# Extra filler matmuls on the tensor engine around tile 1's transpose and layers, targeting spare columns of `ps_x`

A Trainium2 kernel in raw Bass, reviewed for correctness before it was run.

## The reference

~~~python
import numpy as np
import jax
import jax.numpy as jnp
def _softmax(x, axis=-1):
    return jax.nn.softmax(x, axis=axis)
def _gelu(x):
    return jax.nn.gelu(x, approximate=True)
def _silu(x):
    return jax.nn.silu(x)
def _sigmoid(x):
    return jax.nn.sigmoid(x)
def _layernorm(x, axis=-1, eps=1e-05):
    m = jnp.mean(x, axis=axis, keepdims=True)
    v = jnp.var(x, axis=axis, keepdims=True)
    return (x - m) / jnp.sqrt(v + eps)
def _scatter_add(tgt, idx, src, axis=0):
    return tgt.at[idx].add(src)
def _segment_sum(src, seg, n):
    return jax.ops.segment_sum(src, seg, n)
kernel_name = 'mk_rec_standalone_d1_rec_r8_ae1365'
def setup_inputs(seed: int=0):
    np.random.seed(seed)
    _w = jnp.asarray
    def _rec_inputs():
        import jax
        import jax.numpy as jnp
        _rk = jax.random.key(seed)
        r_interactions = jnp.stack([jax.random.randint(jax.random.fold_in(jax.random.fold_in(_rk, 1), 0), (2048,), 1, 9997, jnp.int32), jax.random.randint(jax.random.fold_in(jax.random.fold_in(_rk, 1), 1), (2048,), 7, 1250, jnp.int32)], axis=1)
        return r_interactions
    r_interactions = _rec_inputs()
    def _L0_rec_setup():
        import jax, jax.numpy as jnp
        import numpy as np
        NUM_USERS = 12500
        NUM_ITEMS = 1250
        USER_DIM = 32
        ITEM_DIM = 32
        H1 = 128
        H2 = 128
        BATCH = 512
        key = jax.random.key(seed)
        ks = jax.random.split(key, 10)
        interactions = jax.random.randint(ks[0], (BATCH, 2), 0, NUM_ITEMS, dtype=jnp.int64)
        users_emb_w = jax.random.normal(ks[1], (NUM_USERS, USER_DIM), dtype=jnp.float32)
        items_emb_w = jax.random.normal(ks[2], (NUM_ITEMS, ITEM_DIM), dtype=jnp.float32)
        d_in = USER_DIM + ITEM_DIM
        w1 = jax.random.normal(ks[3], (H1, d_in), dtype=jnp.float32) / np.sqrt(d_in)
        b1 = jnp.zeros((H1,), dtype=jnp.float32)
        w2 = jax.random.normal(ks[4], (H2, H1), dtype=jnp.float32) / np.sqrt(H1)
        b2 = jnp.zeros((H2,), dtype=jnp.float32)
        head_in = NUM_ITEMS + H2
        w_head = jax.random.normal(ks[5], (NUM_ITEMS, head_in), dtype=jnp.float32) / np.sqrt(head_in)
        b_head = jnp.zeros((NUM_ITEMS,), dtype=jnp.float32)
        return {'interactions': interactions, 'users_emb_w': users_emb_w, 'items_emb_w': items_emb_w, 'w1': w1, 'b1': b1, 'w2': w2, 'b2': b2, 'w_head': w_head, 'b_head': b_head}
    _L0_rec_all = _L0_rec_setup()
    _L0_rec_in = {k: v for k, v in _L0_rec_all.items() if k in ('users_emb_w', 'items_emb_w', 'w1', 'b1', 'w2', 'b2', 'w_head', 'b_head')}
    del _L0_rec_all
    return {'r_interactions': r_interactions, 'L0_rec_users_emb_w': _L0_rec_in['users_emb_w'], 'L0_rec_items_emb_w': _L0_rec_in['items_emb_w'], 'L0_rec_w1': _L0_rec_in['w1'], 'L0_rec_b1': _L0_rec_in['b1'], 'L0_rec_w2': _L0_rec_in['w2'], 'L0_rec_b2': _L0_rec_in['b2'], 'L0_rec_w_head': _L0_rec_in['w_head'], 'L0_rec_b_head': _L0_rec_in['b_head']}
def reference(r_interactions, L0_rec_users_emb_w, L0_rec_items_emb_w, L0_rec_w1, L0_rec_b1, L0_rec_w2, L0_rec_b2, L0_rec_w_head, L0_rec_b_head):
    import jax
    import jax.numpy as jnp
    def _L0_rec_ref(interactions, users_emb_w, items_emb_w, w1, b1, w2, b2, w_head, b_head):
        import jax, jax.numpy as jnp
        import numpy as np
        NUM_USERS = 12500
        NUM_ITEMS = 1250
        USER_DIM = 32
        ITEM_DIM = 32
        H1 = 128
        H2 = 128
        BATCH = 512
        users = interactions[:, 0]
        items = interactions[:, 1]
        all_embed = jnp.concatenate([users_emb_w[users], items_emb_w[items]], axis=1)
        h = jax.nn.relu(all_embed @ w1.T + b1)
        h = jax.nn.relu(h @ w2.T + b2)
        cross = jax.nn.one_hot(items, NUM_ITEMS, dtype=h.dtype)
        head_in = jnp.concatenate([cross, h], axis=1)
        return jax.nn.sigmoid(head_in @ w_head.T + b_head)
    y = _L0_rec_ref(r_interactions, L0_rec_users_emb_w, L0_rec_items_emb_w, L0_rec_w1, L0_rec_b1, L0_rec_w2, L0_rec_b2, L0_rec_w_head, L0_rec_b_head)
    return y
_drawn_inputs = setup_inputs
def setup_inputs(seed=0):
    import zlib
    import numpy as np
    out = dict(_drawn_inputs(seed))
    spreads = {'L0_rec_b1': (0.0, 0.8), 'L0_rec_b2': (0.0, 0.762), 'L0_rec_b_head': (0.0, 0.1)}
    factors = {}
    for name, (base, spread) in spreads.items():
        noise = np.random.default_rng([zlib.crc32(name.encode()), seed]).standard_normal(out[name].shape)
        drawn = base * np.exp(spread * noise) if base else spread * noise
        out[name] = jnp.asarray(drawn.astype(out[name].dtype))
    for name, factor in factors.items():
        out[name] = (out[name] * factor).astype(out[name].dtype)
    return out
~~~

## The kernel before

This version passed the check below.

~~~python
from contextlib import ExitStack
import concourse.bass as bass
from concourse import mybir
P = 128
BANK = 512
SLOTS = 2
IN_FLIGHT = 4
LEAD = 5
EARLY = 6
WARM = 3
WARM_SHORT = (4, 3)
HALVED = tuple(range(1, 14))
STORED_WHOLE = (9, 10, 11)
ITEM_FIRST = 2
ALU = mybir.AluOpType
ACT = mybir.ActivationFunctionType
F32 = mybir.dt.float32
F32R = mybir.dt.float32r
I32 = mybir.dt.int32
def rec_head_kernel(nc, pairs, user_rows, item_rows, w1T, b1, w2T, b2, w_hiddenT, b_head, out):
    B = pairs.shape[0]
    UD = user_rows.shape[1]
    K1, H1 = w1T.shape
    H2, N = w_hiddenT.shape
    ID = K1 - UD
    ITEM_ROW = ID + N
    ROW = UD + ITEM_ROW
    TILES = B // P
    LAST = TILES - 1
    LO_ROW = 32
    chunks = [(c, min(BANK, N - c)) for c in range(0, N, BANK)]
    halves = [(0, N // 2), (N // 2, N - N // 2)]
    BANKS = len(chunks)
    parts = [halves if t in HALVED else chunks for t in range(TILES)]
    stores = [[(0, N)] if t in STORED_WHOLE else parts[t] for t in range(TILES)]
    def parts_until(t):
        return sum(len(p) for p in parts[:t + 1])
    def banks_until(t):
        return sum(BANKS for u in range(t + 1) if u not in HALVED)
    assert B % P == 0 and H1 == P and H2 == P and 2 * K1 == P and item_rows.shape[1] == ITEM_ROW
    assert TILES > IN_FLIGHT and LAST % 2 == 1 and EARLY % SLOTS == 0
    assert all(parts_until(t) == 2 * t + 3 for t in range(LAST - 1))
    pairs_v = pairs.rearrange("(p t) c -> p (t c)", p=P)
    out_v = out.rearrange("(p t) n -> p (t n)", p=P)
    bias_v = b_head.rearrange("(a n) -> a n", a=1)
    with ExitStack() as ctx:
        def sb(name, shape, dt):
            return ctx.enter_context(nc.sbuf_tensor(name, shape, dt))
        def psum(name, shape, dt):
            return ctx.enter_context(nc.psum_tensor(name, shape, dt))
        def sem(name):
            return ctx.enter_context(nc.semaphore(name))
        rows = sb("rows", [P, TILES * ROW], F32)
        idx = sb("idx", [P, TILES * 2], I32)
        ident = sb("ident", [P, P], F32)
        w1T_f = sb("w1T_f", [2 * K1, H1], F32)
        w1T_hi = sb("w1T_hi", [2 * K1, H1], F32R)
        w1T_lo = sb("w1T_lo", [2 * K1, H1], F32R)
        w2T_sb = sb("w2T_sb", [H1, H2], F32)
        b12_rows = sb("b12_rows", [2, P], F32)
        b12_sb = sb("b12_sb", [P, 2], F32)
        w_hid_f = sb("w_hid_f", [H2, N], F32)
        w_hid_hi = sb("w_hid_hi", [H2, N], F32R)
        w_hid_lo = sb("w_hid_lo", [H2, N], F32R)
        bias_f = sb("bias_f", [LO_ROW + 1, N], F32)
        bias_hi = sb("bias_hi", [LO_ROW + 1, N], F32R)
        bias_parts = sb("bias_parts", [P, N], F32R)
        bias_sel = sb("bias_sel", [P, P], F32R)
        warm = sb("warm", [P, 1], F32)
        warm_pe = sb("warm_pe", [P, BANK], F32)
        emb = sb("emb", [P, 2 * K1], F32)
        embT = sb("embT", [2 * K1, P], F32R)
        h1T = sb("h1T", [H1, P], F32)
        h2T_f = sb("h2T_f", [H2, P], F32)
        h2T_hi = [sb(f"h2T_hi{s}", [H2, P], F32R) for s in range(SLOTS)]
        h2T_lo = [sb(f"h2T_lo{s}", [H2, P], F32R) for s in range(SLOTS)]
        acc = [psum(f"acc{s}", [P, BANKS * BANK], F32) for s in range(SLOTS)]
        ps_x = psum("ps_x", [P, BANK], F32)
        ps_h = psum("ps_h", [P, BANK], F32)
        s_idx = sem("s_idx")
        s_w1 = sem("s_w1")
        s_w2 = sem("s_w2")
        s_b12 = sem("s_b12")
        s_b12_T = sem("s_b12_T")
        s_b12_sb = sem("s_b12_sb")
        s_hidden = sem("s_hidden")
        s_bhead = sem("s_bhead")
        s_rows = [sem(f"s_rows{t}") for t in range(TILES)]
        s_zero = sem("s_zero")
        s_ident = sem("s_ident")
        s_const = sem("s_const")
        s_warm_pe = sem("s_warm_pe")
        s_hid_hi = sem("s_hid_hi")
        s_hid_f = sem("s_hid_f")
        s_hid_lo = sem("s_hid_lo")
        s_bias_hi = sem("s_bias_hi")
        s_bias_hi_row = sem("s_bias_hi_row")
        s_bias_lo_row = sem("s_bias_lo_row")
        s_w1_parts = sem("s_w1_parts")
        s_emb_hi = sem("s_emb_hi")
        s_emb = sem("s_emb")
        s_xT = sem("s_xT")
        s_embT = sem("s_embT")
        s_l1 = sem("s_l1")
        s_h1 = sem("s_h1")
        s_l2 = sem("s_l2")
        s_h2_hi = sem("s_h2_hi")
        s_h2 = sem("s_h2")
        s_h2_lo = sem("s_h2_lo")
        s_acc = sem("s_acc")
        s_sum = sem("s_sum")
        s_prob = sem("s_prob")
        s_out = sem("s_out")
        s_bank_acc = sem("s_bank_acc")
        def second_layer(t):
            return (ps_x if t == 0 else ps_h)[:, P:2 * P]
        def embedding(t):
            return rows[:, t * ROW:t * ROW + K1]
        def logits(t, c=0, n=N):
            return rows[:, t * ROW + K1 + c:t * ROW + K1 + c + n]
        block = ctx.enter_context(nc.Block())
        @block.sync
        def _(sp):
            sp.dma_start(idx[:], pairs_v).then_inc(s_idx, 16)
            sp.dma_start(w_hid_f[:], w_hiddenT).then_inc(s_hidden, 16)
            for half in range(2):
                sp.dma_start(w1T_f[half * K1:(half + 1) * K1, :], w1T).then_inc(s_w1, 16)
            sp.dma_start(w2T_sb[:], w2T).then_inc(s_w2, 16)
            for t in range(TILES):
                for i, (c, n) in enumerate(stores[t][:-1] if t == LAST else stores[t]):
                    sp.wait_ge(s_prob, parts_until(t) if t in STORED_WHOLE else parts_until(t - 1) + i + 1)
                    sp.dma_start(out_v[:, t * N + c:t * N + c + n], logits(t, c, n)).then_inc(s_out, 16)
            sp.wait_ge(s_out, 16 * sum(len(s) for s in stores))
        @block.gpsimd
        def _(pool):
            pool.wait_ge(s_zero, 1)
            nc.gpsimd.affine_select(out=ident[:], in_=ident[:], compare_op=ALU.not_equal, fill=1.0, base=0,
                                    pattern=[[-1, P]], channel_multiplier=1).then_inc(s_ident, 1)
            pool.wait_ge(s_idx, 16)
            def item_gather(t):
                if t >= LEAD:
                    pool.wait_ge(s_embT, t - LEAD + 1)
                elif t >= IN_FLIGHT:
                    pool.wait_ge(s_rows[t - IN_FLIGHT], 32)
                at = t * ROW
                nc.gpsimd.indirect_dma_start(
                    out=rows[:, at + UD:at + ROW], out_offset=None, in_=item_rows,
                    in_offset=bass.IndirectOffsetOnAxis(ap=idx[:, 2 * t + 1:2 * t + 2], axis=0),
                ).then_inc(s_rows[t], 16)
            def user_gather(t):
                at = t * ROW
                nc.gpsimd.indirect_dma_start(
                    out=rows[:, at:at + UD], out_offset=None, in_=user_rows,
                    in_offset=bass.IndirectOffsetOnAxis(ap=idx[:, 2 * t:2 * t + 1], axis=0),
                ).then_inc(s_rows[t], 16)
            for t in range(TILES):
                if t < ITEM_FIRST:
                    item_gather(t)
                if t + 1 >= ITEM_FIRST and t < LAST:
                    item_gather(t + 1)
                user_gather(t)
        @block.vector
        def _(dve):
            nc.vector.memset(ident[:], 0.0).then_inc(s_zero, 1)
            nc.vector.memset(warm_pe[:], 0.0).then_inc(s_warm_pe, 1)
            nc.vector.memset(warm[:], 0.0).then_inc(s_const, 1)
            nc.vector.memset(bias_sel[:].bitcast(F32), 0.0).then_inc(s_const, 1)
            nc.vector.memset(bias_parts[:].bitcast(F32), 0.0).then_inc(s_const, 1)
            dve.wait_ge(s_const, 3)
            nc.vector.memset(bias_sel[0:1, :].bitcast(F32), 1.0).then_inc(s_const, 1)
            nc.vector.memset(bias_sel[LO_ROW:LO_ROW + 1, :].bitcast(F32), 1.0).then_inc(s_const, 1)
            dve.wait_ge(s_bhead, 32)
            nc.vector.tensor_copy(bias_hi[LO_ROW:LO_ROW + 1, :], bias_f[LO_ROW:LO_ROW + 1, :]).then_inc(s_bias_hi, 1)
            dve.wait_ge(s_bias_hi, 1)
            nc.vector.tensor_tensor(bias_parts[LO_ROW:LO_ROW + 1, :], bias_f[LO_ROW:LO_ROW + 1, :],
                                    bias_hi[LO_ROW:LO_ROW + 1, :].bitcast(F32),
                                    ALU.subtract).then_inc(s_bias_lo_row, 1)
            dve.wait_ge(s_b12_T, 1)
            nc.vector.tensor_copy(b12_sb[:], ps_h[:, 0:2]).then_inc(s_b12_sb, 1)
            dve.wait_ge(s_w1, 32)
            nc.vector.tensor_copy(w1T_hi[:], w1T_f[:]).then_inc(s_w1_parts, 1)
            dve.wait_ge(s_w1_parts, 1)
            nc.vector.tensor_tensor(w1T_lo[:], w1T_f[:], w1T_hi[:].bitcast(F32), ALU.subtract).then_inc(s_w1_parts, 1)
            def split_hidden(i):
                c, n = chunks[i]
                dve.wait_ge(s_hid_hi, i + 1)
                dve.wait_ge(s_hid_f, i + 1)
                nc.vector.tensor_tensor(w_hid_lo[:, c:c + n], acc[1][:, c:c + n], w_hid_hi[:, c:c + n].bitcast(F32),
                                        ALU.subtract).then_inc(s_hid_lo, 1)
            def split_emb(t):
                dve.wait_ge(s_rows[t], 32)
                if t >= 1:
                    dve.wait_ge(s_xT, t)
                nc.vector.tensor_copy(emb[:, 0:K1].bitcast(F32R), embedding(t)).then_inc(s_emb_hi, 1)
                dve.wait_ge(s_emb_hi, t + 1)
                nc.vector.tensor_tensor(emb[:, K1:2 * K1], embedding(t), emb[:, 0:K1], ALU.subtract).then_inc(s_emb, 1)
            def copy_embT(t):
                dve.wait_ge(s_xT, t + 1)
                nc.vector.tensor_copy(embT[:], ps_x[:, 0:P]).then_inc(s_embT, 1)
            def split_h2(t):
                dve.wait_ge(s_h2, t + 1)
                nc.vector.tensor_tensor(h2T_lo[t % SLOTS][:], h2T_f[:], h2T_hi[t % SLOTS][:].bitcast(F32),
                                        ALU.subtract).then_inc(s_h2_lo, 1)
            def add_rows(t):
                for i in range(len(parts[t])):
                    add_part(t, i)
            def add_part(t, i):
                c, n = parts[t][i]
                if t in HALVED:
                    dve.wait_ge(s_acc, t)
                else:
                    dve.wait_ge(s_bank_acc, banks_until(t - 1) + i + 1)
                nc.vector.tensor_tensor(logits(t, c, n), acc[t % SLOTS][:, c:c + n], logits(t, c, n),
                                        ALU.add).then_inc(s_sum, 1)
            split_hidden(0)
            split_emb(0)
            copy_embT(0)
            split_hidden(1)
            split_hidden(2)
            split_h2(0)
            add_part(0, 0)
            split_emb(1)
            add_part(0, 1)
            copy_embT(1)
            add_part(0, 2)
            split_emb(2)
            copy_embT(2)
            split_h2(1)
            split_emb(3)
            copy_embT(3)
            for t in range(2, EARLY):
                add_part(t - 1, 0)
                split_h2(t)
                add_part(t - 1, 1)
                split_emb(t + 2)
                copy_embT(t + 2)
            for t in range(EARLY, LAST - 1):
                add_part(t - 1, 0)
                split_h2(t)
                split_emb(t + 2)
                add_part(t - 1, 1)
                copy_embT(t + 2)
            add_part(LAST - 2, 0)
            split_h2(LAST - 1)
            add_part(LAST - 2, 1)
            split_h2(LAST)
            add_rows(LAST - 1)
            add_rows(LAST)
        @block.scalar
        def _(act):
            act.dma_start(bias_f[LO_ROW:LO_ROW + 1, :], bias_v).then_inc(s_bhead, 16)
            act.dma_start(bias_f[0:1, :], bias_v).then_inc(s_bhead, 16)
            act.dma_start(b12_rows[0:1, :], b1.rearrange("(a p) -> a p", a=1)).then_inc(s_b12, 16)
            act.dma_start(b12_rows[1:2, :], b2.rearrange("(a p) -> a p", a=1)).then_inc(s_b12, 16)
            act.wait_ge(s_const, 1)
            nc.scalar.activation(warm[:], warm[:], ACT.Sigmoid)
            act.wait_ge(s_const, 3)
            act.wait_ge(s_bhead, 32)
            nc.scalar.activation(bias_parts[0:1, :], bias_f[0:1, :], ACT.Copy).then_inc(s_bias_hi_row, 1)
            act.wait_ge(s_hidden, 16)
            for c, n in chunks:
                nc.scalar.activation(w_hid_hi[:, c:c + n], w_hid_f[:, c:c + n], ACT.Copy).then_inc(s_hid_hi, 1)
                nc.scalar.activation(acc[1][:, c:c + n], w_hid_f[:, c:c + n], ACT.Copy).then_inc(s_hid_f, 1)
            def relu_1(t):
                act.wait_ge(s_l1, t + 1)
                nc.scalar.activation(h1T[:], ps_h[:, 0:P], ACT.Relu, bias=b12_sb[:, 0:1]).then_inc(s_h1, 1)
            def relu_2(t):
                act.wait_ge(s_l2, t + 1)
                nc.scalar.activation(h2T_hi[t % SLOTS][:], second_layer(t), ACT.Relu,
                                     bias=b12_sb[:, 1:2]).then_inc(s_h2_hi, 1)
                if t >= 1:
                    act.wait_ge(s_h2_lo, t)
                nc.scalar.activation(h2T_f[:], second_layer(t), ACT.Relu, bias=b12_sb[:, 1:2]).then_inc(s_h2, 1)
            def sigmoid(t, i):
                c, n = parts[t][i]
                act.wait_ge(s_sum, parts_until(t - 1) + i + 1)
                nc.scalar.activation(logits(t, c, n), logits(t, c, n), ACT.Sigmoid).then_inc(s_prob, 1)
            act.wait_ge(s_b12_sb, 1)
            relu_1(0)
            relu_2(0)
            sigmoid(0, 0)
            sigmoid(0, 1)
            relu_1(1)
            sigmoid(0, 2)
            relu_2(1)
            relu_1(2)
            relu_2(2)
            for t in range(2, LAST):
                relu_1(t + 1)
                sigmoid(t - 1, 0)
                relu_2(t + 1)
                sigmoid(t - 1, 1)
            for t in range(LAST - 1, TILES):
                for i in range(len(parts[t])):
                    sigmoid(t, i)
            c, n = parts[LAST][-1]
            act.wait_ge(s_prob, parts_until(LAST))
            act.dma_start(out_v[:, LAST * N + c:LAST * N + c + n], logits(LAST, c, n)).then_inc(s_out, 16)
        @block.tensor
        def _(pe):
            def transpose(t):
                pe.wait_ge(s_emb, t + 1)
                nc.tensor.transpose(ps_x[:, 0:P], emb[:], ident[:]).then_inc(s_xT, 1)
            def layer_1(t):
                pe.wait_ge(s_embT, t + 1)
                nc.tensor.matmul(ps_h[:, 0:P], w1T_hi[:], embT[:], start=True, stop=False)
                nc.tensor.matmul(ps_h[:, 0:P], w1T_lo[:], embT[:], start=False, stop=True).then_inc(s_l1, 1)
            def next_layer_1(t):
                pe.wait_ge(s_h2, t)
                layer_1(t)
            def layer_2(t, sums=second_layer(1)):
                pe.wait_ge(s_h1, t + 1)
                nc.tensor.matmul(sums, w2T_sb[:], h1T[:], start=True, stop=True).then_inc(s_l2, 1)
            def one_pass(s, h, w, first, end, banks=chunks):
                for c, n in banks:
                    last = nc.tensor.matmul(acc[s][:, c:c + n], h, w[:, c:c + n], start=first, stop=end)
                return last
            def bias_pass(t, banks=chunks):
                if t == 1:
                    pe.wait_ge(s_hid_lo, BANKS)
                one_pass(t, bias_sel[:], bias_parts, True, False, banks)
            def hi_pass(t, s):
                pe.wait_ge(s_h2_hi, t + 1)
                one_pass(s, h2T_hi[s][:], w_hid_hi, False, False)
            def hi_lo_pass(s):
                one_pass(s, h2T_hi[s][:], w_hid_lo, False, False)
            def lo_pass(t, s):
                pe.wait_ge(s_h2_lo, t + 1)
                one_pass(s, h2T_lo[s][:], w_hid_hi, False, True).then_inc(s_acc, 1)
            def bank_bias(t, i):
                s = t % SLOTS
                c, n = chunks[i]
                pe.wait_ge(s_sum, parts_until(t - SLOTS))
                nc.tensor.matmul(acc[s][:, c:c + n], bias_sel[:], bias_parts[:, c:c + n], start=True, stop=False)
            def bank_hi(t, i):
                s = t % SLOTS
                c, n = chunks[i]
                pe.wait_ge(s_h2_hi, t + 1)
                nc.tensor.matmul(acc[s][:, c:c + n], h2T_hi[s][:], w_hid_hi[:, c:c + n], start=False, stop=False)
                if t == 0:
                    pe.wait_ge(s_hid_lo, i + 1)
                nc.tensor.matmul(acc[s][:, c:c + n], h2T_hi[s][:], w_hid_lo[:, c:c + n], start=False, stop=False)
            def bank_lo(t, i):
                s = t % SLOTS
                c, n = chunks[i]
                pe.wait_ge(s_h2_lo, t + 1)
                nc.tensor.matmul(acc[s][:, c:c + n], h2T_lo[s][:], w_hid_hi[:, c:c + n],
                                 start=False, stop=True).then_inc(s_bank_acc, 1)
            def bank_head(t, i):
                if t >= SLOTS:
                    bank_bias(t, i)
                bank_hi(t, i)
                bank_lo(t, i)
            def warm_up(count, cols):
                for _ in range(count):
                    nc.tensor.matmul(acc[0][:, 0:cols], warm_pe[:, 0:P], warm_pe[:, 0:cols], start=True, stop=True)
            pe.wait_ge(s_warm_pe, 1)
            warm_up(WARM, BANK)
            pe.wait_ge(s_ident, 1)
            pe.wait_ge(s_b12, 32)
            nc.tensor.transpose(ps_h[:, 0:2], b12_rows[:], ident[0:2, 0:2]).then_inc(s_b12_T, 1)
            for bank, count in enumerate(WARM_SHORT):
                pe.wait_ge(s_hid_hi, bank + 1)
                warm_up(count, P)
            transpose(0)
            warm_up(3, P)
            pe.wait_ge(s_w1_parts, 2)
            layer_1(0)
            pe.wait_ge(s_const, 5)
            pe.wait_ge(s_bias_hi_row, 1)
            pe.wait_ge(s_bias_lo_row, 1)
            bias_pass(0)
            pe.wait_ge(s_w2, 16)
            layer_2(0, second_layer(0))
            bias_pass(1)
            bank_hi(0, 0)
            bank_hi(0, 1)
            bank_lo(0, 0)
            bank_hi(0, 2)
            bank_lo(0, 1)
            bank_lo(0, 2)
            pe.wait_ge(s_h2, 1)
            transpose(1)
            layer_1(1)
            layer_2(1)
            pe.wait_ge(s_sum, parts_until(0))
            one_pass(0, bias_sel[:], bias_parts, True, False)
            transpose(2)
            hi_pass(1, 1)
            next_layer_1(2)
            hi_lo_pass(1)
            layer_2(2)
            transpose(3)
            lo_pass(1, 1)
            for t in range(2, EARLY):
                s = t % SLOTS
                if t > 2:
                    pe.wait_ge(s_sum, parts_until(t - SLOTS))
                    one_pass(s, bias_sel[:], bias_parts, True, False)
                next_layer_1(t + 1)
                hi_pass(t, s)
                hi_lo_pass(s)
                layer_2(t + 1)
                lo_pass(t, s)
                transpose(t + 2)
            with pe.Fori(EARLY // 2, LAST // 2) as i:
                for s in range(SLOTS):
                    t = 2 * i + s
                    pe.wait_ge(s_sum, 4 * i + (2 * s - 1))
                    one_pass(s, bias_sel[:], bias_parts, True, False)
                    next_layer_1(t + 1)
                    hi_pass(t, s)
                    hi_lo_pass(s)
                    layer_2(t + 1)
                    transpose(t + 2)
                    lo_pass(t, s)
            bank_bias(LAST - 1, 0)
            next_layer_1(LAST)
            bank_hi(LAST - 1, 0)
            layer_2(LAST)
            bank_lo(LAST - 1, 0)
            bank_head(LAST - 1, 1)
            bank_head(LAST - 1, 2)
            bank_head(LAST, 0)
            bank_head(LAST, 1)
            bank_head(LAST, 2)
def kernel(r_interactions, L0_rec_users_emb_w, L0_rec_items_emb_w, L0_rec_w1, L0_rec_b1, L0_rec_w2, L0_rec_b2,
           L0_rec_w_head, L0_rec_b_head):
    import numpy as np
    import concourse.bacc as bacc
    from concourse.bass_utils import run_bass_kernel_spmd
    n_items = L0_rec_w_head.shape[0]
    head = np.asarray(L0_rec_w_head)
    arrays = {
        "pairs": np.asarray(r_interactions),
        "user_rows": np.asarray(L0_rec_users_emb_w),
        "item_rows": np.concatenate([np.asarray(L0_rec_items_emb_w), head[:, :n_items].T], axis=1),
        "w1T": np.asarray(L0_rec_w1).T,
        "b1": np.asarray(L0_rec_b1),
        "w2T": np.asarray(L0_rec_w2).T,
        "b2": np.asarray(L0_rec_b2),
        "w_hiddenT": head[:, n_items:].T,
        "b_head": np.asarray(L0_rec_b_head),
    }
    arrays = {name: np.ascontiguousarray(a) for name, a in arrays.items()}
    nc = bacc.Bacc("TRN2", target_bir_lowering=False, num_devices=1)
    args = [nc.dram_tensor(name, a.shape, mybir.dt.from_np(a.dtype), kind="ExternalInput").ap()
            for name, a in arrays.items()]
    args.append(nc.dram_tensor("probs", (r_interactions.shape[0], n_items), F32, kind="ExternalOutput").ap())
    rec_head_kernel(nc, *args)
    r = run_bass_kernel_spmd(nc, [arrays], core_ids=[0])
    return r.results[0]["probs"]
~~~

## The change

The change keeps the tensor engine busy between tile 0's head and tile 1's small matmuls, where it would otherwise idle on semaphores and let its clock drop back. A helper, `stay_warm(count)`, issues 128-column matmuls of the zeroed `warm_pe` tile into columns 256 to 383 of `ps_x`, which nothing reads. It runs three times: before `transpose(1)`, before `layer_1(1)` and before `layer_2(1)`. No result should change.

~~~diff
--- before.py
+++ after.py
@@ -353,8 +353,11 @@
                 bank_lo(t, i)
             def warm_up(count, cols):
                 for _ in range(count):
                     nc.tensor.matmul(acc[0][:, 0:cols], warm_pe[:, 0:P], warm_pe[:, 0:cols], start=True, stop=True)
+            def stay_warm(count):
+                for _ in range(count):
+                    nc.tensor.matmul(ps_x[:, 2 * P:3 * P], warm_pe[:, 0:P], warm_pe[:, 0:P], start=True, stop=True)
             pe.wait_ge(s_warm_pe, 1)
             warm_up(WARM, BANK)
             pe.wait_ge(s_ident, 1)
             pe.wait_ge(s_b12, 32)
@@ -379,10 +382,13 @@
             bank_hi(0, 2)
             bank_lo(0, 1)
             bank_lo(0, 2)
             pe.wait_ge(s_h2, 1)
+            stay_warm(3)
             transpose(1)
+            stay_warm(4)
             layer_1(1)
+            stay_warm(3)
             layer_2(1)
             pe.wait_ge(s_sum, parts_until(0))
             one_pass(0, bias_sel[:], bias_parts, True, False)
             transpose(2)
~~~

## The check

The check is the build for the chip, then a run in the instruction-level simulator with its race detector on. The run must end, and the outputs must be finite and agree with the reference within bounds. The ways it can end:

A. it passes
B. a data race: two accesses to the same memory (SBUF, PSUM or DRAM) that nothing orders, a PSUM bank conflict among them
C. a semaphore race: a wait that different increments can meet, or an increment or clear that is not ordered with a wait and can change what the wait sees
D. deadlock or hang: instructions wait on each other for ever, whether the build finds the cycle, the simulator stops, or the run times out
E. NaN or inf turns up in an output or on the way
F. wrong values: finite, but they differ from the reference by more than the check allows
G. a read of memory that was never written or still holds another tile's data, or an access out of bounds
H. the build refuses the kernel: no space, an operand or instruction that the hardware rules do not allow, or a check of the builder such as low-precision accumulation
I. the chip stops the program with an error

## The review, before the run

The change adds only PE instructions and no semaphore operations. The question is what each group of filler matmuls may overlap in the bank it writes.

**PSUM layout.** `acc` takes two slots of three banks, and `ps_x` and `ps_h` take one bank each, so all 8 banks are in use. `ps_x` is `[P, BANK]` fp32, exactly one 2 KiB bank. It holds the transpose output in columns 0:128, tile 0's second layer in 128:256 and now the filler in 256:384. All three regions span all 128 partitions, so they share one bank in all four quadrants. The Trainium skill (PSUM page) says PE may not write a bank and quadrant while VectorE or ScalarE reads it, even at disjoint columns. Unused columns are therefore not enough.

The old code already respects this. `pe.wait_ge(s_h2, 1)` before `transpose(1)` separates a write of columns 0:128 from `relu_2(0)`'s reads of 128:256. `next_layer_1` does the same for `ps_h`.

**First group, `stay_warm(3)` before `transpose(1)`.** Earlier readers of `ps_x` are `copy_embT(0)` and the two activations of `relu_2(0)`. The first is finished because `layer_1(0)` waited for `s_embT >= 1`. The second is finished because `s_h2` is incremented by the later of its two activations. Safe.

**Second group, `stay_warm(4)` after `transpose(1)`.** This is the place that deserves the least trust.
- `transpose(1)` raises `s_xT` to 2.
- That releases DVE's `copy_embT(1)`: `dve.wait_ge(s_xT, t + 1)`, then `tensor_copy(embT[:], ps_x[:, 0:P])`.
- PE does not wait for that copy before the four filler matmuls. The wait for `s_embT >= 2` sits inside `layer_1(1)`, after them.
- DVE waits for nothing that follows the fillers either.

So four PE writes and one DVE read of the same bank and quadrants are unordered. Before the change PE went straight to the `s_embT` wait, and the bank was quiet during the copy.

Rough timing also makes the overlap likely. After `split_emb(1)` DVE runs `add_part(0, 1)`, 512 fp32 columns out of PSUM, about 0.66 µs. It then starts the copy. PE reaches `transpose(1)` at about the time `split_emb(1)` ends, delayed somewhat by the first filler group. It then streams four fp32 matmuls, a few hundred nanoseconds or more. The copy probably starts inside that stretch, and no semaphore prevents it.

**Third group, `stay_warm(3)` after `layer_1(1)`.** `layer_1(1)` has waited for `s_embT >= 2`, so the copy is over. The next reader, `copy_embT(2)`, needs `s_xT >= 3` from `transpose(2)`, which is later in PE order. ACT is reading `ps_h` for `relu_1(1)`, a different bank. Safe.

**Accumulation bits.** `start=True` clears the written bits of the whole `ps_x` bank. Its other writers are transposes and the single-matmul `layer_2(0)`, so no open group is lost. `layer_1` accumulates in `ps_h`, which the filler does not touch.

**Values and initialisation.** `warm_pe` is set to zero and `pe.wait_ge(s_warm_pe, 1)` precedes every use. Columns 256:384 are never read. In a simulator that keeps addresses exact, the copied columns 0:128 keep their values, so wrong numbers or NaN are unlikely to come first.

**Counts and deadlock.** No increments or waits are added. PE order around `s_h2`, `s_emb`, `s_embT`, `s_h1` and `s_sum` is unchanged, and the fillers only delay. No new cycle and no new semaphore ambiguity.

**Build rules.** A 128×128 fp32 stationary operand, 128 fp32 moving columns and an output inside one bank match the existing `warm_up(count, P)`. No PSUM allocation is added.

**Loop.** The `Fori` body and later tiles are untouched.

The one suspicion left open is the second group against `copy_embT(1)`, an unordered PE write and DVE read of one PSUM bank. An ordering through `s_embT >= 2` before those four matmuls, or a target bank with no active reader, would cure it.

Chances: A 5%, B 91%, C 1%, D 0.5%, E 0.5%, F 0.5%, G 0.5%, H 0.5%, I 0.5%.

Forecast: B.

## The result

The version failed with a data race.

~~~text
PsumBankConflict: PSUM bank conflict (core 0): DVE READ(ps_x) and the earlier PE WRITE(ps_x) both use PSUM bank 6, partitions 0-31, and nothing orders them: the earlier instruction is PE instruction #41 and engine DVE is only synchronized with PE instructions through #37. Two engines may not access one 2048-byte PSUM bank within the same 32-partition quadrant at the same time, reads included and whether or not their bytes overlap (here partitions 0-127 on PE and 0-127 on DVE): the bank is one single-ported RAM per partition and the hardware does not arbitrate. On trn2 the NEFF runs to completion and NRT reports TRAINIUM_NC_ERROR_TYPE_PSUM_COLLISION (NRT_EXEC_COMPLETED_WITH_ERR, code 1004), a colliding read can return corrupted data and a colliding Activation or DVE write is mostly dropped; measured for every pairing of a PE write, an Activation read or write and a DVE read or write in one block, clean across quadrants and across banks. Order the two with a semaphore wait, or put them on different banks. (neuron-cc's scheduler fences such pairs, in a pass concourse does not run; Tile serializes the accesses to each PSUM bank.)
Prior Instruction I-730 :  PE Matmult out=[dt.float32@ps_x_set+256:[[512, 128], [1, 128]]] in=[dt.float32@warm_pe_set:[[512, 128], [1, 128]], dt.float32@warm_pe_set:[[512, 128], [1, 128]]] start_tensor_calc=True stop_tensor_calc=True tile_size=(128, 128) tile_position=(0, 0) 
Current Instruction I-282 : DVE TensorCopy wait:S[s_xT]>=2 out=[dt.float32r@embT_set:[[128, 128], [1, 128]]] in=[dt.float32@ps_x_set:[[512, 128], [1, 128]]]  update:S[s_embT]++1
~~~

## The repair

A later version passed the same check. Against the failing version:

~~~diff
--- before.py
+++ after.py
@@ -356,7 +356,7 @@
                     nc.tensor.matmul(acc[0][:, 0:cols], warm_pe[:, 0:P], warm_pe[:, 0:cols], start=True, stop=True)
             def stay_warm(count):
                 for _ in range(count):
-                    nc.tensor.matmul(ps_x[:, 2 * P:3 * P], warm_pe[:, 0:P], warm_pe[:, 0:P], start=True, stop=True)
+                    nc.tensor.matmul(acc[1][:, 0:P], warm_pe[:, 0:P], warm_pe[:, 0:P], start=False, stop=False)
             pe.wait_ge(s_warm_pe, 1)
             warm_up(WARM, BANK)
             pe.wait_ge(s_ident, 1)
~~~

## Why

**Fault.** The failing version issues `stay_warm(4)` directly after `transpose(1)`. Each filler writes `ps_x[:, 2 * P:3 * P]` on all 128 partitions. `ps_x` is `[P, BANK]` fp32, which is one 2 KiB bank, so columns 256:384 share it with the transposed embedding in columns 0:128.

`transpose(1)` raises `s_xT` to 2. That is the one wait `copy_embT(1)` itself makes: `dve.wait_ge(s_xT, t + 1)` and then `nc.vector.tensor_copy(embT[:], ps_x[:, 0:P])`. PE's own wait for that copy, `pe.wait_ge(s_embT, t + 1)`, is inside `layer_1(1)`, after the four fillers. Nothing makes the fillers wait for the copy, or the copy wait for the fillers.

**The message, counted.** PE matmuls and transposes, numbered from 1 in code order:

- `warm_up(WARM, BANK)`: 1–3
- transpose of `b12_rows`: 4
- `WARM_SHORT` groups, 4 and 3: 5–11
- `transpose(0)`: 12
- `warm_up(3, P)`: 13–15
- `layer_1(0)`: 16–17
- `bias_pass(0)`: 18–20
- `layer_2(0, second_layer(0))`: 21
- `bias_pass(1)`: 22–24
- three `bank_hi` (two matmuls each) and three `bank_lo`: 25–33
- `stay_warm(3)`: 34–36
- `transpose(1)`: 37
- `stay_warm(4)`: 38–41

This agrees with the tool. DVE is synchronized with PE "only … through #37", the transpose, while the conflicting write is #41, the fourth filler. The printed output `ps_x_set+256` and the reader's `wait:S[s_xT]>=2` are the same two instructions. The fault is a bank conflict. The filler's bytes are disjoint from the columns the copy reads.

**Repair.** The helper's matmul now writes `acc[1][:, 0:P]`, with `start=False, stop=False`. These are two separate changes on one line.

The new target removes the race. ACT's early writes to `acc[1]` and DVE's reads in `split_hidden` are finished, because `bias_pass(1)` waits for `s_hid_lo` to reach `BANKS`. The next reader is `add_part(1, 0)`, which waits for `s_acc >= 1`. That increment comes from `lo_pass(1, 1)`, later in PE order than all three filler groups. During the fillers only PE uses `acc[1]`.

The flags make that target numerically safe. `bias_pass(1)` has already opened tile 1's accumulation in `acc[1]` with `start=True`. By the PSUM rules, a filler with `start=True` there would overwrite the bias in columns 0:128 and clear the bank's written bits, so the next pass would overwrite the rest of that bank's bias too (not run). With `start=False`, a product of the zeroed `warm_pe` adds zero to the partial sums. Keeping `ps_x` and changing only the flags would leave the race (not run).

The repair is a cure and does not merely silence the check, because no reader of the filler's bank is active. The call sites and their counts are unchanged and have nothing to do with the repair.

**Not settled.** The message names one pair. That the first and third groups were ordered on `ps_x` follows from the code, through `s_h2 >= 1` and `s_embT >= 2`. Whether #41 and the copy overlapped in time is not shown, only that nothing orders them. What the fillers do for the clock is also not shown.

## On a chip

Yes, if the copy and a filler overlap in time: the Trainium skill's PSUM page reports that a PE write and a VectorE read of one bank and quadrant raise `PSUM_COLLISION` (status 1004), with the read mostly returning wrong data, near the edge of the overlap even without the error. Here a wrong read would corrupt `embT` and so the rows of tile 1. No chip run is shown, so how often the two would meet is unknown.

## The review in hindsight

The review was right in both place and letter. The deciding step was to look past column ranges to banks, "Unused columns are therefore not enough", and then to ask for each filler group which reader of `ps_x` was still pending. For the second group it found that `transpose(1)` releases `copy_embT(1)`, while PE's matching wait "sits inside `layer_1(1)`, after them". The tool names exactly that pair.

It also named the kind of cure that was used, a target bank with no active reader.

One estimate is not confirmed by the run: "The copy probably starts inside that stretch". The message shows only that the two accesses are unordered, and it calls the filler write the earlier one. The forecast did not depend on this estimate.

## What to carry to other kernels

When filler or scratch matmuls are added, check the whole PSUM bank and quadrant they write: spare columns do not separate engines. A producer's increment can release its reader at once, so any later write by the producing engine to the same bank and quadrant must be ordered with that reader, for example by a wait for that reader before the write, or by making the reader wait for the write. If the filler moves into a bank and quadrant with an open accumulation, it must not carry the start flag, and it must add zero wherever it lands on the open sums.
